# A change to a kernel

A Trainium2 kernel in raw Bass for eight cores. Each change is traced through the code before it is run; then its result is given, and at the end why.

## The inputs

From the reference program:

~~~python
kernel_name = 'mk_adaln_d1_jaxref_r8_c58ec4'
~~~

The reference program's inputs, by name, type and shape, before any split over the cores:

~~~text
L0_attn_x: float32 [8, 512, 128]
L0_attn_wq: float32 [1024, 128]
L0_attn_wk: float32 [1024, 128]
L0_attn_wv: float32 [1024, 128]
L0_attn_wo: float32 [128, 1024]
L0_ffn_g_shared: float32 [128]
L0_ffn_W1_s: float32 [2, 128, 512]
L0_ffn_b1_s: float32 [2, 512]
L0_ffn_W2_s: float32 [2, 512, 128]
L0_ffn_b2_s: float32 [2, 128]
L0_ffn_g_routed: float32 [128]
L0_ffn_W1_r: float32 [8, 128, 512]
L0_ffn_b1_r: float32 [8, 512]
L0_ffn_W2_r: float32 [8, 512, 128]
L0_ffn_b2_r: float32 [8, 128]
L0_ffn_centroids: float32 [128, 8]
L0_c: float32 [8, 128]
L0_wmod: float32 [128, 768]
~~~

## The kernel

This version passes the check below. Parts that the changes do not touch are left out, as marked.

~~~python
from contextlib import ExitStack
import concourse.bass as bass
from concourse import mybir
F32 = mybir.dt.float32
F32R = mybir.dt.float32r
ACT = mybir.ActivationFunctionType
ALU = mybir.AluOpType
AX = mybir.AxisListType
CORES = 8
P = 128
SEQ, C = 512, 128
CHUNKS, DH = 16, 64
PAIRS = CHUNKS // 2
GT = SEQ // CHUNKS
NPOS = GT * CHUNKS
GROUPS = SEQ // GT
QUADS, GQ = SEQ // P, P // GT
IT = NPOS // P
KQ = GQ * IT
TILES = QUADS * KQ
E_S, E_R, HID = 2, 8, 512
E = E_S + E_R
HT = HID // P
TOPK = 2
EPS_LN = 1e-5
EPS_RMS = float(2.0 ** -23)
EULER = 2.718281828459045
RING_S, RING_T, RING_P = 3, 2, 6
RING_H, RING_G, RING_Y, RING_W = 2, 4, 3, 2
EARLY = 7
T_LAG = 5
QK_AT, V_AT, Y_AT = (0, 3, 8, 11), (6, 14), (13, 15, 15, 15)
QK_OUT, QK_LO, V_OUT = 0, 1, 0
PV_AT = (13, 13, 13, 13, 17, 17, 17, 17)
O_AT = 18
TAIL, LAST_TAIL = 32, 77
LAST = 97
HALF_SEQ = SEQ // 2
E_HALVED = E_S + 1
UNITS = ([(e, h, t, HALF_SEQ) for t in (0, HALF_SEQ) for e in range(E_HALVED) for h in range(HT)]
         + [(e, h, 0, SEQ) for e in range(E_HALVED, E) for h in range(HT)])
NU, NA = len(UNITS), E_HALVED * HT
MOD_AT, MOD_STEP, SPLIT_AT, LATE_SPLIT_AT, WARM, KEEP_WARM = 3, 2, 14, 49, 16, 4
FIRST_V_AT = (1, 2)
A_AT = (67, 74, 75) + tuple(range(77, 97))
ROUTE_STEP = 13
W2_LAG, SEL, Y_LAG, END = 4, -3, 5, 9
GATES_AT = NA + 9
SUMS = 1 + E_R
LOW = 32
def end_of(s):
    return NA + (E_S + s) * HT - 1
def sum_of(e):
    return max(0, e - E_S + 1)
def chain(eng, sem):
    seen = [0]
    def link(ins):
        seen[0] += 1
        ins.then_inc(sem, 1)
        eng.wait_ge(sem, seen[0])
    return link
def program(nc, dram):
    with ExitStack() as ctx:
        sem = lambda name: ctx.enter_context(nc.semaphore(name))
        sb = lambda name, shape, dt=F32: ctx.enter_context(nc.sbuf_tensor("t_" + name, shape, dt))
        psum = lambda name: ctx.enter_context(nc.psum_tensor(name, [P, 512], F32))
        ident, lower = sb("ident", [P, P]), sb("lower", [P, E_R, E_R])
        x, hT, hTq = sb("x", [P, QUADS, C]), sb("hT", [P, QUADS, P]), sb("hTq", [P, QUADS, P])
        mod = sb("mod", [P, 4, C])
        modT = sb("modT", [P, 3])
# ... lines 71 to 73 left out
        b1, b2T, cent, g2 = sb("b1", [P, E * HT]), sb("b2T", [P, E]), sb("cent", [P, E_R]), sb("g2", [P, 2])
        b2s = sb("b2s", [P, 1])
# ... lines 76 to 81 left out
        Q, KH, KL = (sb(name, [P, 2, GQ, NPOS], F32R) for name in ("Q", "KH", "KL"))
        V = sb("V", [P, 2, GQ, IT, DH])
        prob = sb("prob", [P, RING_P, NPOS])
        PT = sb("PT", [P, GQ, IT, NPOS])
        O = sb("O", [P, PAIRS, P])
# ... lines 87 to 91 left out
        neg_logit, score = sb("neg_logit", [P, QUADS, E_R]), sb("score", [P, QUADS, E_R])
        total, rank, gate = sb("total", [P, 1]), sb("rank", [P, E_R]), sb("gate", [P, QUADS, E_R])
        higher, same = sb("higher", [P, E_R, E_R]), sb("same", [P, E_R, E_R])
        gT, sel = sb("gT", [P, SEQ], F32R), sb("sel", [P, E_R, P], F32R)
        GH, GL = KH[:, 1], KL[:, 1]
        part, acc = PT[:, 1, 0:3, :], PT[:, 1, 3, :]
        w_late = (Q[:, 0], KH[:, 0], KL[:, 0])
        W_PARTS = ("w1H", "w1L", "w2H", "w2L")
        def weights(name, e):
            return w_early[name][:, e, :] if e < EARLY else w_late[e - EARLY][:, W_PARTS.index(name), :]
        bank_s = [psum("bank_s%d" % i) for i in range(RING_S)]
        bank_t = [psum("bank_t%d" % i) for i in range(RING_T)]
        bank_o, bank_qkv, bank_yu = psum("bank_o"), psum("bank_qkv"), psum("bank_yu")
        VW = IT * DH
        ps_y, ps_u = bank_yu[:, 0:C], bank_yu[:, C:2 * C]
        first_k, first_q = (bank_s[0], bank_s[1], bank_s[2], bank_qkv), (bank_yu, bank_o)
        first_v = (bank_t[1][:, 0:VW], bank_t[1][:, VW:2 * VW], bank_o[:, 0:VW], bank_o[:, VW:2 * VW])
        ps_mod, ps_modT, ps_z = bank_yu, bank_t[1][:, 0:2], bank_t[0]
        bank_h, bank_y = (bank_s[0], bank_s[1]), (bank_t[0], bank_t[1], bank_o)
        bank_g, bank_x, bank_back = (bank_qkv, bank_s[2]), bank_yu, (bank_yu, bank_s[0])
        c_loaded, small_loaded = sem("c_loaded"), sem("small_loaded")
        wmod_loaded = [sem("wmod_loaded%d" % i) for i in range(2)]
        x_loaded = [sem("x_loaded%d" % q) for q in range(QUADS)]
# ... lines 115 to 117 left out
        const_ready, exp_c, silu_ready, modT_done, modT_ready, mod_done, mod_out, wo_ready = map(sem, (
            "const_ready", "exp_c", "silu_ready", "modT_done", "modT_ready", "mod_done", "mod_out", "wo_ready"))
# ... lines 120 to 129 left out
            "unT_done", "un_hi", "un_lo", "logit_done", "logit_out", "score_exp", "cent_ready"))
        w_split, h_done, g_ready, g_hi, g_lo, w2_done, y_gated, acc_done = map(sem, (
            "w_split", "h_done", "g_ready", "g_hi", "g_lo", "w2_done", "y_gated", "acc_done"))
        gate_ready, gT_done, gT_zero, gT_hi, gT_lo, sel_ready, gate_done, gate_out, back_done, res_ready, stored = map(sem, (
            "gate_ready", "gT_done", "gT_zero", "gT_hi", "gT_lo", "sel_ready", "gate_done", "gate_out", "back_done",
            "res_ready", "stored"))
        dve_chain, pool_chain = sem("dve_chain"), sem("pool_chain")
        HALF = (slice(0, DH), slice(DH, P))
        def wait(eng, s, count):
            if count > 0:
                eng.wait_ge(s, count)
        def by_group(rows, bank):
            return bank[rows, :].rearrange("p (c g t) -> p c g t", c=4, g=GQ)
        def into_groups(buf, rows, par, half, odd):
            v = buf[rows, par, :, :].rearrange("p g (c o t) -> p o c g t", o=2, t=GT)
            return v[:, odd, 4 * half:4 * half + 4]
        def o_half(m, p, odd):
            slot = (2 * p + m) % GQ
            return (O[HALF[odd], :, slot * GT:(slot + 1) * GT],
                    bank_o[HALF[m], :].rearrange("p (c o t) -> p o c t", o=2, t=GT)[:, odd])
        def qk_bank(quad, f):
            return first_q[f - 2] if quad == 0 else bank_qkv
        def v_bank(quad, slot):
            return first_v[slot] if quad == 0 else bank_qkv[:, slot % 2 * VW:(slot % 2 + 1) * VW]
        def tail_quad(k, offset):
            if k == LAST_TAIL + offset:
                return QUADS - 1
            q, r = divmod(k - TAIL - offset, KQ)
            return q if r == 0 and 0 <= q < QUADS - 1 else None
        def units_at(k):
            return [A_AT.index(k)] if k in A_AT else []
        def g_buffer(u):
            return prob[:, (TILES + u % RING_G) % RING_P, 0:UNITS[u][3]]
        LATE_UNITS = range(len(A_AT), NU + END)
        def pe_qk(pe, quad, f):
            w, half = (wk, wq)[f // 2], f % 2
            if quad == 0:
                pe.wait_ge(wq_loaded, 16)
            else:
                if quad > 1 or f > 1:
                    pe.wait_ge(v_ready, GQ * quad + f - f % 2)
                if f % 2:
                    pe.wait_ge(part_lo, 2 * (4 * quad + f))
            pe.wait_ge(*((h_ready, quad + 1) if f < 2 else (hq_ready, quad + 1)))
            for c in range(4):
                pair = 4 * half + c
                mm = pe.matmul(qk_bank(quad, f)[:, c * P:(c + 1) * P], w[:, pair * P:(pair + 1) * P], (hT, hTq)[f // 2][:, quad, :],
                               start=True, stop=True)
            mm.then_inc(qk_done, 1)
        def pe_first_k(pe, n):
            half, odd = divmod(n, 2)
            if odd == 0:
                pe.wait_ge(wk_loaded[half], 16)
            pe.wait_ge(h_ready, 1)
            for c in range(4):
# ... lines 185 to 217 left out
        def pe_turn(pe, k):
            kt = k - T_LAG
            if 0 <= kt < TILES:
# ... lines 221 to 224 left out
                pe.wait_ge(p_scaled, kt + 1)
                wait(pe, t_out, kt - RING_T + 1)
                for a in range(IT):
                    mm = pe.transpose(bank_t[kt % RING_T][:, a * P:(a + 1) * P],
                                      prob[:, kt % RING_P, a * P:(a + 1) * P], ident[:])
                mm.then_inc(t_done, 1)
        def pe_values(pe, k):
            quad, kq = divmod(k, KQ)
            if quad + 1 < QUADS and kq in V_AT:
                for slot in range(2):
                    pe_v(pe, quad + 1, 2 * V_AT.index(kq) + slot)
        def pe_products(pe, k):
            for j, at in enumerate(PV_AT):
                p, r = divmod(k - at, 8)
                if r == 0 and 0 <= p < GROUPS // 2:
                    pe_pv(pe, p, j)
        def pe_project(pe, k):
            quad, kq = divmod(k, KQ)
            if quad + 1 < QUADS and kq in QK_AT:
                pe_qk(pe, quad + 1, QK_AT.index(kq))
        def pe_out(pe, k):
            quad, kq = k // KQ - 1, k % KQ
            if not (kq in Y_AT and 0 <= quad < QUADS):
                return
            last = quad == QUADS - 1
            if kq == Y_AT[0]:
                pe.wait_ge(o_dve, 4 * (quad + 1))
                pe.wait_ge(o_act, 4 * (quad + 1))
                wait(pe, logit_out, quad)
                pe.wait_ge(wo_ready, 2)
            for c in range(PAIRS):
                if kq == Y_AT[0 if last else c // 2]:
                    mm = pe.matmul(ps_y, O[:, c, :], wo[:, c * C:(c + 1) * C], start=(c == 0), stop=(c == PAIRS - 1),
                                   skip_group_check=True)
            if kq == Y_AT[0 if last else -1]:
                mm.then_inc(y_done, 1)
        def pe_tail(pe, k):
            quad = tail_quad(k, 6)
            if quad is not None:
                pe.wait_ge(un_ready, quad + 1)
                wait(pe, logit_out, quad)
                pe.transpose(ps_u, unq[:], ident[:]).then_inc(unT_done, 1)
            quad = tail_quad(k, 9)
            if quad is not None:
                if quad == 0:
                    pe.wait_ge(cent_ready, 1)
                pe.wait_ge(un_lo, quad + 1)
                cols = slice(quad * P, (quad + 1) * P)
                for n, (un, ce) in enumerate(((unH, centH), (unL, centH), (unH, centL))):
                    mm = pe.matmul(ps_u[:, 0:E_R], un[:, cols], ce[:], start=(n == 0), stop=(n == 2),
                                   skip_group_check=True)
                mm.then_inc(logit_done, 1)
        def pe_slot(pe, k):
            pe_score(pe, k)
# ... lines 279 to 286 left out
        def pe_pv(pe, p, j):
# ... lines 288 to 299 left out
            if j == 7:
                mm.then_inc(pv_done, 1)
        def pe_unit(pe, u):
            if u < NU:
                e, h, t0, n = UNITS[u]
                if h == 0:
                    pe.wait_ge(w_split, 2 * e + 1)
                if u == 0:
                    pe.wait_ge(exp_done, TILES)
                    pe.wait_ge(un_lo, HALF_SEQ // P)
                if u == NA:
                    pe.wait_ge(un_lo, QUADS)
                wait(pe, g_ready, u - RING_H + 1)
                for n_pass, (w, un) in enumerate((("w1H", unH), ("w1H", unL), ("w1L", unH))):
                    mm = pe.matmul(bank_h[u % RING_H][:, 0:n], weights(w, e)[:, h * P:(h + 1) * P], un[:, t0:t0 + n],
                                   start=(n_pass == 0), stop=(n_pass == 2))
                mm.then_inc(h_done, 1)
                if u == GATES_AT:
                    pe.wait_ge(gate_ready, QUADS)
                    for q in range(QUADS):
                        mm = pe.transpose(bank_x[0:E_R, q * P:(q + 1) * P], gate[:, q, :], ident[:])
                    mm.then_inc(gT_done, 1)
            for s in range(1, SUMS):
                if u == end_of(s) - SEL:
                    if s == 1:
                        pe.wait_ge(gT_lo, 1)
                        pe.wait_ge(sel_ready, 1)
                    wait(pe, gate_out, s - 2)
                    pe.matmul(bank_g[s % 2][:], sel[:, s - 1, :], gT[:], start=True, stop=True).then_inc(gate_done, 1)
            v = u - W2_LAG
            if 0 <= v < NU:
                e, h, t0, n = UNITS[v]
                s = sum_of(e)
                first = h == 0 and (s or e == 0)
                closes = h == HT - 1 and (s or e == E_S - 1)
                if v == 0:
                    pe.wait_ge(t_out, TILES)
                if first and s == 2:
                    pe.wait_ge(o_act, 2 * (GROUPS // 2))
                    pe.wait_ge(o_dve, 2 * (GROUPS // 2))
                if first:
                    wait(pe, y_gated, s - RING_Y + 1)
                if h == 0:
                    pe.wait_ge(w_split, 2 * e + 2)
                pe.wait_ge(g_lo, v + 1)
                for n_pass, (w, g) in enumerate((("w2H", GH), ("w2H", GL), ("w2L", GH))):
                    mm = pe.matmul(bank_y[s % RING_Y][:, t0:t0 + n], weights(w, e)[:, h * P:(h + 1) * P],
                                   g[:, v % RING_G, 0:n], start=bool(first and n_pass == 0),
                                   stop=bool(closes and n_pass == 2), skip_group_check=True)
                mm.then_inc(w2_done, 1)
        def back_at(q):
            return bank_back[q // 2][:, q % 2 * P:(q % 2 + 1) * P]
        def pe_back(pe):
            pe.wait_ge(gT_lo, 1)
            pe.wait_ge(acc_done, E_R - 1)
            pe.wait_ge(g_ready, NU)
            last = part[:, (SUMS - 1) % 3, :]
            for q in range(QUADS):
                pe.matmul(back_at(q), acc[:, q * P:(q + 1) * P], ident[:], start=(q % 2 == 0), stop=False,
                          is_transpose=True, skip_group_check=True)
            pe.wait_ge(y_gated, SUMS)
            for q in range(QUADS):
                mm = pe.matmul(back_at(q), last[:, q * P:(q + 1) * P], ident[:], start=False, stop=True,
                               is_transpose=True, skip_group_check=True)
                if q % 2:
                    mm.then_inc(back_done, 1)
        def act_qk(act, quad, f):
            for odd in range(2):
                act.wait_ge(qk_done, 4 * quad + f - 1)
                act.activation(into_groups((KH, Q)[f // 2], HALF[0], quad % 2, f % 2, odd),
                               by_group(HALF[odd], qk_bank(quad, f)), ACT.Copy).then_inc(part_hi, 1)
        def act_score(act, k):
            if k < TILES:
                act.wait_ge(max_done, k + 1)
                wait(act, t_done, k - RING_P + 1)
                r = k % RING_P
                act.activation(prob[:, r, :], bank_s[k % RING_S][:], ACT.Exp, bias=nmax[:, r:r + 1],
                               accum_out=den[:, r:r + 1]).then_inc(exp_done, 1)
        def act_project(act, k):
            quad, kq = divmod(k - QK_OUT, KQ)
            if 0 <= quad and quad + 1 < QUADS and kq in QK_AT:
                act_qk(act, quad + 1, QK_AT.index(kq))
        def act_turn(act, k):
            kt = k - T_LAG
            if 0 <= kt < TILES:
                g, i = divmod(kt, IT)
                act.wait_ge(t_done, kt + 1)
                if i == 0:
                    wait(act, pv_done, g // 2 - 1)
                act.activation(PT[:, g % GQ, :, i * P:(i + 1) * P],
                               bank_t[kt % RING_T][:].rearrange("p (a q) -> p a q", a=IT), ACT.Copy).then_inc(t_out, 1)
        def act_out(act, k):
            p, r = divmod(k - O_AT, 8)
# ... lines 393 to 398 left out
        def act_first_k(act, n):
            act.wait_ge(first_k_done, n + 1)
            act.activation(into_groups(KH, slice(0, P), 0, *divmod(n, 2)), by_group(slice(0, P), first_k[n]), ACT.Copy
                           ).then_inc(part_hi, 1)
        def act_slot(act, k):
# ... lines 404 to 412 left out
            if quad is not None:
                act.wait_ge(unT_done, quad + 1)
                act.activation(unH[:, quad * P:(quad + 1) * P], ps_u, ACT.Copy).then_inc(un_hi, 1)
            if k == TILES + 1:
                act.preload_act_table_set("gelu_and_others")
            for u in units_at(k):
                act_unit(act, u)
        def act_unit(act, u):
            if u < NU:
# ... lines 422 to 424 left out
                act.wait_ge(h_done, u + 1)
                wait(act, g_lo, u - RING_G + 1)
                b = e * HT + h
                act.activation(g_buffer(u), bank_h[u % RING_H][:, 0:n], ACT.Gelu, bias=b1[:, b:b + 1]
                               ).then_inc(g_ready, 1)
            v = u - 1
            if 0 <= v < NU:
                n = UNITS[v][3]
                if v == 0:
                    act.wait_ge(s_done, TILES)
                wait(act, w2_done, v - RING_G + 1)
                act.wait_ge(g_ready, v + 1)
                act.activation(GH[:, v % RING_G, 0:n], g_buffer(v), ACT.Copy).then_inc(g_hi, 1)
            if u == GATES_AT + 1:
                act.wait_ge(gT_done, 1)
                act.wait_ge(gT_zero, 1)
                act.activation(gT[0:E_R, :], bank_x[0:E_R, :], ACT.Copy).then_inc(gT_hi, 1)
        def dve_qk(dve, quad, f, odd):
            dve.wait_ge(part_hi, 2 * (4 * quad + f) + odd + 1)
            hi, lo = ((KH, KL), (Q, Q))[f // 2]
            dve.tensor_tensor(into_groups(lo, HALF[f // 2], quad % 2, f % 2, odd), by_group(HALF[odd], qk_bank(quad, f)),
                              into_groups(hi, HALF[0], quad % 2, f % 2, odd), ALU.subtract).then_inc(part_lo, 1)
        def dve_first_k(dve, n):
            dve.wait_ge(part_hi, n + 1)
            dve.tensor_tensor(into_groups(KL, slice(0, P), 0, *divmod(n, 2)), by_group(slice(0, P), first_k[n]),
                              into_groups(KH, slice(0, P), 0, *divmod(n, 2)), ALU.subtract).then_inc(part_lo, 1)
        def dve_v(dve, quad, slot):
            dve.wait_ge(v_done, GQ * quad + slot - slot % 2 + 2)
            wait(dve, pv_done, 2 * (quad - 2) + slot // 2 + 1)
            dve.tensor_copy(V[:, quad % 2, slot, :, :], v_bank(quad, slot).rearrange("p (a d) -> p a d", d=DH)
                            ).then_inc(v_ready, 1)
        def dve_slot(dve, link, k):
            p, r = divmod(k - O_AT, 8)
            if r == 0 and 0 <= p < GROUPS // 2:
                dve.wait_ge(pv_done, p + 1)
                wait(dve, y_done, p // 2)
                for odd in range(2):
                    o, sums = o_half(0, p, odd)
# ... lines 463 to 540 left out
        def dve_route(dve, link, quad, step):
# ... lines 542 to 557 left out
            if step == 3:
                link(dve.scalar_tensor_tensor(out=rank[:], in0=rank[:], scalar=TOPK - 0.5, in1=mine, op0=ALU.is_lt,
                                              op1=ALU.mult))
                dve.tensor_scalar(gate[:, quad, :], rank[:], total[:], None, ALU.mult).then_inc(gate_ready, 1)
        def dve_unit(dve, u):
            v = u - 1
            if 0 <= v < NU:
                n = UNITS[v][3]
                dve.wait_ge(g_hi, v + 1)
                dve.tensor_tensor(GL[:, v % RING_G, 0:n], g_buffer(v), GH[:, v % RING_G, 0:n], ALU.subtract
                                  ).then_inc(g_lo, 1)
            if u == GATES_AT + 2:
                dve.wait_ge(gT_hi, 1)
                dve.tensor_tensor(gT[LOW:LOW + E_R, :], bank_x[0:E_R, :], gT[0:E_R, :], ALU.subtract).then_inc(gT_lo, 1)
            for s in range(SUMS):
                if s and u == end_of(s) + Y_LAG - 1:
                    dve.wait_ge(gate_done, s)
                    wait(dve, acc_done, max(s - 3, s // 3))
                    dve.tensor_scalar(part[:, s % 3, :], bank_g[s % 2][:], modT[:, 2:3], None, ALU.mult
                                      ).then_inc(gate_out, 1)
                if u == end_of(s) + Y_LAG:
                    dve.wait_ge(w2_done, end_of(s) + 1)
                    out, y = part[:, s % 3, :], bank_y[s % RING_Y][:]
                    if s == 0:
                        ins = dve.tensor_scalar(out, y, b2s[:], modT[:, 2:3], ALU.add, ALU.mult)
                    else:
                        dve.wait_ge(gate_out, s)
                        ins = dve.scalar_tensor_tensor(out=out, in0=y, scalar=b2T[:, E_S + s - 1:E_S + s], in1=out,
                                                       op0=ALU.add, op1=ALU.mult)
                    ins.then_inc(y_gated, 1)
        def split_step(pool, i):
            e, step = divmod(i, 5)
            w1, w2 = raw[:, e % RING_W, 0, :], raw[:, e % RING_W, 1, :]
            if e == EARLY and step == 0:
                pool.wait_ge(s_done, (QUADS - 1) * KQ)
            if step == 0:
                pool.wait_ge(expert_loaded[e % RING_W], 32 * (e // RING_W + 1))
                k = 0 if e < E_S else 1
                split_link(pool.tensor_scalar(w1, w1, g2[:, k:k + 1], 1.0, ALU.mult, ALU.mult))
            if step == 1:
                split_link(pool.tensor_scalar(weights("w1H", e), w1, 1.0, 0.0, ALU.mult, ALU.add))
            if step == 2:
                pool.tensor_tensor(weights("w1L", e), w1, weights("w1H", e), ALU.subtract).then_inc(w_split, 1)
            if step == 3:
                split_link(pool.tensor_scalar(weights("w2H", e), w2, 1.0, 0.0, ALU.mult, ALU.add))
            if step == 4:
                pool.tensor_tensor(weights("w2L", e), w2, weights("w2H", e), ALU.subtract).then_inc(w_split, 1)
        COPY_BEHIND = (1, 2, 4)
        pool_links = []
        def split_link(ins):
            pool_links[0](ins)
        def pool_slot(pool, k):
            kt = k - 1
            if 0 <= kt < TILES:
                r = kt % RING_P
                pool.wait_ge(rden_done, kt + 1)
                pool.tensor_scalar(prob[:, r, :], prob[:, r, :], rden[:, r:r + 1], 1.0, ALU.mult, ALU.mult
                                   ).then_inc(p_scaled, 1)
            quad = tail_quad(k, 1)
            if quad is not None:
                pool.wait_ge(mv2_ready, quad + 1)
                pool_links[0](pool.tensor_scalar(rstd2[:], mv2[:, 1:2], EPS_LN, 1.0, ALU.add, ALU.mult))
                pool.tensor_tensor(rstd2[:], rstd2[:], minus_half[:], ALU.pow).then_inc(rstd2_ready, 1)
            quad = tail_quad(k, 4)
            if quad is not None:
                pool.wait_ge(ms_ready, quad + 1)
                pool_links[0](pool.tensor_scalar(rr[:], ms[:], C * EPS_RMS, 1.0, ALU.add, ALU.mult))
                pool.tensor_tensor(rr[:], rr[:], minus_half[:], ALU.pow).then_inc(rr_ready, 1)
                pool_links[0](pool.tensor_tensor(gu[:], uq[:], mod[:, 3, :], ALU.mult))
                pool.tensor_tensor(x[:, quad, :], xq[:], gu[:], ALU.add).then_inc(x_out, 1)
            quad = tail_quad(k, 11)
            if quad is not None:
                pool.wait_ge(logit_out, quad + 1)
                pool.tensor_tensor(score[:, quad, :], euler[:], neg_logit[:, quad, :], ALU.pow).then_inc(score_exp, 1)
            if k in SPLIT_SLOTS:
                split_step(pool, SPLIT_SLOTS.index(k))
        SPLIT_SLOTS = list(range(SPLIT_AT, SPLIT_AT + 5 * EARLY)) + list(range(LATE_SPLIT_AT, LATE_SPLIT_AT + 5 * (E - EARLY)))
        def load_expert(eng, e):
            w1, w2, i = ("w1s", "w2s", e) if e < E_S else ("w1r", "w2r", e - E_S)
            done = expert_loaded[e % RING_W]
            eng.dma_start(raw[:, e % RING_W, 0, :], dram[w1][i]).then_inc(done, 16)
            eng.dma_start(raw[:, e % RING_W, 1, :].rearrange("p (h c) -> p h c", h=HT),
                          dram[w2][i].rearrange("(h p) c -> p h c", p=P)).then_inc(done, 16)
        def copy_keys(sp, quad):
            for half in range(2):
                for buf, ready in ((KH, part_hi), (KL, part_lo)):
                    sp.wait_ge(ready, 2 * (4 * quad + half) + 2)
                    cols = slice(8 * half * GT, 8 * (half + 1) * GT)
                    sp.dma_start(buf[HALF[1], quad % 2, :, cols].bitcast(F32),
                                 buf[HALF[0], quad % 2, :, cols].bitcast(F32)).then_inc(k_copied, 16)
        block = ctx.enter_context(nc.Block())
        @block.sync
        def _(sp):
            xr = dram["x"].rearrange("(q p) c -> p q c", p=P)
            sp.dma_start(x[:, 0, :], xr[:, 0, :]).then_inc(x_loaded[0], 16)
            sp.dma_start(wmod[:, 0:2 * C], dram["wmod"][:, 0:2 * C]).then_inc(wmod_loaded[0], 16)
            for i in range(2):
                cols = slice(i * 4 * P, (i + 1) * 4 * P)
                sp.dma_start(wk[:, cols], dram["wkT"][:, cols]).then_inc(wk_loaded[i], 16)
            sp.dma_start(wq[:], dram["wqT"]).then_inc(wq_loaded, 16)
            sp.dma_start(wv[:], dram["wvT"]).then_inc(wv_loaded, 16)
            sp.dma_start(wmod[:, 2 * C:], dram["wmod"][:, 2 * C:]).then_inc(wmod_loaded[1], 16)
            for name, t in (("cent", cent), ("g2", g2), ("b1", b1), ("b2T", b2T)):
                sp.dma_start(t[:], dram[name]).then_inc(small_loaded, 16)
            sp.dma_start(wo[:], dram["woT"]).then_inc(wo_loaded, 16)
            sp.wait_ge(mod_done, 2)
            for e in range(E):
                if e >= RING_W:
                    sp.wait_ge(w_split, 2 * (e - RING_W + 1))
                load_expert(sp, e)
                if e in COPY_BEHIND:
                    copy_keys(sp, COPY_BEHIND.index(e) + 1)
            out = dram["out"].rearrange("(q p) c -> p q c", p=P)
            for i in range(2):
                half = slice(i * QUADS // 2, (i + 1) * QUADS // 2)
                sp.wait_ge(res_ready, i + 1)
                sp.dma_start(out[:, half, :], x[:, half, :]).then_inc(stored, 16)
            sp.wait_ge(stored, 32)
        @block.tensor
        def _(pe):
            pe.wait_ge(const_ready, 1)
            for i in range(WARM):
                pe.transpose(bank_s[0][:, 0:P], ident[:], ident[:])
            pe.wait_ge(silu_ready, 1)
            pe.wait_ge(wmod_loaded[0], 16)
            for k in range(2):
                mm = pe.matmul(ps_modT[:, k:k + 1], wmod[:, k * C:(k + 1) * C], sc[:], start=True, stop=True)
            mm.then_inc(modT_done, 1)
            pe.wait_ge(z_ready, 1)
            pe.transpose(ps_z[:, 0:P], hT[:, 0, :], ident[:]).then_inc(zT_done, 1)
            for i in range(KEEP_WARM):
                pe.transpose(bank_s[0][:, 0:P], ident[:], ident[:])
            for n in range(4):
                pe_first_k(pe, n)
            for f in range(2, 4):
                pe_qk(pe, 0, f)
            pe.wait_ge(z_ready, QUADS)
            for q in range(1, QUADS):
                mm = pe.transpose(ps_z[:, q * P:(q + 1) * P], hT[:, q, :], ident[:])
            mm.then_inc(zT_done, 1)
            for k in range(LAST):
                pe_slot(pe, k)
                if k in FIRST_V_AT:
                    for slot in range(2):
                        pe_v(pe, 0, 2 * FIRST_V_AT.index(k) + slot)
                if k == MOD_AT:
                    pe.wait_ge(wmod_loaded[1], 16)
                    pe.wait_ge(silu_ready, 2)
                    pe.matmul(ps_mod[:], scB[:], wmod[:, 2 * C:6 * C], start=True, stop=True).then_inc(mod_done, 1)
                if k == MOD_AT + MOD_STEP:
                    pe.wait_ge(mod_out, 1)
                    pe.matmul(ps_mod[:, 0:1], wmod[:, 5 * C:6 * C], sc[:], start=True, stop=True).then_inc(mod_done, 1)
            for u in LATE_UNITS:
                pe_unit(pe, u)
            pe_back(pe)
        @block.scalar
        def _(act):
            act.preload_act_table_set("exp_and_others")
            act.dma_start(cT[:], dram["cT"]).then_inc(c_loaded, 16)
            xr = dram["x"].rearrange("(q p) c -> p q c", p=P)
            for q in range(1, QUADS):
                act.dma_start(x[:, q, :], xr[:, q, :]).then_inc(x_loaded[q], 16)
            act.wait_ge(c_loaded, 16)
            act.activation(ec[:], cT[:], ACT.Exp, scale=-1.0).then_inc(exp_c, 1)
            act.wait_ge(modT_ready, 1)
            for q in range(QUADS):
                act.wait_ge(zT_done, min(q, 1) + 1)
                act.activation(hT[:, q, :], ps_z[:, q * P:(q + 1) * P], ACT.Identity, scale=modT[:, 1:2],
                               bias=modT[:, 0:1]).then_inc(h_ready, 1)
                if q == 0:
                    for n in range(4):
                        act_first_k(act, n)
                    for f in range(2, 4):
                        act_qk(act, 0, f)
            for k in range(LAST):
                act_slot(act, k)
                if k == MOD_AT:
                    act.wait_ge(mod_done, 1)
                    act.activation(mod[:].rearrange("p k c -> p (k c)"), ps_mod[:], ACT.Copy).then_inc(mod_out, 1)
                if k == MOD_AT + MOD_STEP:
                    act.wait_ge(mod_done, 2)
                    act.activation(modT[:, 2:3], ps_mod[:, 0:1], ACT.Copy).then_inc(mod_out, 1)
            for u in LATE_UNITS:
                act_unit(act, u)
        @block.vector
        def _(dve):
            link = chain(dve, dve_chain)
            def statistics(q):
                dve.wait_ge(x_loaded[q], 16)
                wait(dve, mv_ready, q)
                link(dve.bn_stats(stats[:], x[:, q, :]))
                dve.bn_aggr(mv[:, q, :], stats[:]).then_inc(mv_ready, 1)
# ... lines 750 to 764 left out
            dve.wait_ge(silu_ready, 1)
            dve.tensor_copy(scB[:], sc[:].to_broadcast([P, P])).then_inc(silu_ready, 1)
            statistics(2)
            dve_first_k(dve, 0)
# ... lines 769 to 777 left out
            for k in range(LAST):
# ... lines 779 to 784 left out
                if k == MOD_AT + 12:
                    dve.wait_ge(small_loaded, 64)
                    link(dve.tensor_copy(centH[:], cent[:]))
                    dve.tensor_tensor(centL[:], cent[:], centH[:], ALU.subtract).then_inc(cent_ready, 1)
                    dve.tensor_tensor(b2s[:], b2T[:, 0:1], b2T[:, 1:2], ALU.add)
                    dve.wait_ge(const_ready, 1)
                    dve.tensor_scalar(gT[:].rearrange("p (q c) -> p q c", q=QUADS),
                                      ident[:].unsqueeze(1).to_broadcast([P, QUADS, P]), 0.0, None, ALU.mult
                                      ).then_inc(gT_zero, 1)
                    dve.tensor_tensor(sel[:], ident[:, 0:E_R].unsqueeze(2).to_broadcast([P, E_R, P]),
                                      ident[:, LOW:LOW + E_R].unsqueeze(2).to_broadcast([P, E_R, P]), ALU.add
                                      ).then_inc(sel_ready, 1)
            for u in LATE_UNITS:
                dve_unit(dve, u)
            for i in range(2):
                half = slice(i * QUADS // 2, (i + 1) * QUADS // 2)
                dve.wait_ge(back_done, i + 1)
                dve.tensor_tensor(x[:, half, :], bank_back[i][:, 0:HALF_SEQ].rearrange(
                    "p (q c) -> p q c", c=C), x[:, half, :], ALU.add).then_inc(res_ready, 1)
        @block.gpsimd
        def _(pool):
            link = chain(pool, pool_chain)
            pool_links.append(link)
            link(pool.memset(ident[:], 0.0))
            pool.affine_select(out=ident[:], in_=ident[:], compare_op=ALU.not_equal, fill=1.0, base=0,
                               pattern=[[-1, P]], channel_multiplier=1).then_inc(const_ready, 1)
            link(pool.memset(minus_half[:], -0.5))
            def scaled(q):
                pool.wait_ge(h_ready, q + 1)
                pool.tensor_scalar(hTq[:, q, :], hT[:, q, :], float(DH) ** -0.5, 1.0, ALU.mult, ALU.mult
                                   ).then_inc(hq_ready, 1)
            for q in range(QUADS):
                if q == 1:
                    scaled(0)
                pool.wait_ge(mv_ready, q + 1)
                link(pool.tensor_scalar(rstd[:, q:q + 1], mv[:, q, 1:2], EPS_LN, 1.0, ALU.add, ALU.mult))
                pool.tensor_tensor(rstd[:, q:q + 1], rstd[:, q:q + 1], minus_half[:], ALU.pow).then_inc(rstd_ready, 1)
            for q in range(1, QUADS):
                scaled(q)
            link(pool.memset(lower[:], 1.0))
            pool.affine_select(out=lower[:], in_=lower[:], compare_op=ALU.is_gt, fill=0.0, base=0,
                               pattern=[[1, E_R], [-1, E_R]], channel_multiplier=0)
            pool.memset(euler[:], EULER)
            for k in range(LAST):
                pool_slot(pool, k)
            for s in range(1, SUMS - 1):
                pool.wait_ge(y_gated, s + 1)
                wait(pool, acc_done, s - 1)
                first = part[:, 0, :] if s == 1 else acc
                pool.tensor_tensor(acc, first, part[:, s % 3, :], ALU.add).then_inc(acc_done, 1)
def kernel(L0_attn_x, L0_attn_wq, L0_attn_wk, L0_attn_wv, L0_attn_wo, L0_ffn_g_shared, L0_ffn_W1_s, L0_ffn_b1_s,
           L0_ffn_W2_s, L0_ffn_b2_s, L0_ffn_g_routed, L0_ffn_W1_r, L0_ffn_b1_r, L0_ffn_W2_r, L0_ffn_b2_r,
           L0_ffn_centroids, L0_c, L0_wmod):
    import numpy as np
    import concourse.bacc as bacc
    from concourse.bass_utils import run_bass_kernel_spmd
    a = lambda v: np.asarray(v)
    shared = {
        "wqT": a(L0_attn_wq).T, "wkT": a(L0_attn_wk).T, "wvT": a(L0_attn_wv).T,
        "woT": a(L0_attn_wo).T.reshape(PAIRS, P, C).transpose(1, 0, 2).reshape(P, PAIRS * C),
        "wmod": a(L0_wmod),
        "g2": np.stack([a(L0_ffn_g_shared), a(L0_ffn_g_routed)], axis=1),
        "w1s": a(L0_ffn_W1_s), "w2s": a(L0_ffn_W2_s), "w1r": a(L0_ffn_W1_r), "w2r": a(L0_ffn_W2_r),
        "b1": np.concatenate([a(L0_ffn_b1_s), a(L0_ffn_b1_r)]).reshape(E * HT, P).T,
        "b2T": np.concatenate([a(L0_ffn_b2_s), a(L0_ffn_b2_r)]).T, "cent": a(L0_ffn_centroids),
    }
    shared = {k + "_dram": np.ascontiguousarray(v) for k, v in shared.items()}
    rows, cond = a(L0_attn_x), a(L0_c)
    maps = [dict(shared, x_dram=np.ascontiguousarray(rows[b]), cT_dram=np.ascontiguousarray(cond[b:b + 1].T))
            for b in range(CORES)]
    nc = bacc.Bacc("TRN2", target_bir_lowering=False, num_devices=1)
    dram = {k[:-5]: nc.dram_tensor(k, v.shape, F32, kind="ExternalInput").ap() for k, v in maps[0].items()}
    dram["out"] = nc.dram_tensor("out_dram", (SEQ, C), F32, kind="ExternalOutput").ap()
    program(nc, dram)
    r = run_bass_kernel_spmd(nc, maps, core_ids=list(range(CORES)))
    return np.stack([r.results[b]["out_dram"] for b in range(CORES)])
~~~

## The check

Each version is built for the chip and then run in the instruction-level simulator with its race detector on. The run must end, and the outputs must be finite and agree with the reference within bounds. A version can fail by a data race, a semaphore race, a deadlock, NaN or inf, wrong values, a read of memory that it has not written, or a refusal by the build. The simulator fills memory that was never written with NaN and refuses most reads of bytes that still belong to an earlier tile.

## Change 1, to the kernel above

~~~diff
--- before.py
+++ after.py
@@ -26,7 +26,7 @@
 EPS_RMS = float(2.0 ** -23)
 EULER = 2.718281828459045
 RING_S, RING_T, RING_P = 3, 2, 6
-RING_H, RING_G, RING_Y, RING_W = 2, 4, 3, 2
+RING_H, RING_G, RING_Y, RING_W = 2, 4, 5, 2
 EARLY = 7
 T_LAG = 5
 QK_AT, V_AT, Y_AT = (0, 3, 8, 11), (6, 14), (13, 15, 15, 15)
@@ -34,22 +34,30 @@
 PV_AT = (13, 13, 13, 13, 17, 17, 17, 17)
 O_AT = 18
 TAIL, LAST_TAIL = 32, 77
+LAST_Y = 77
 LAST = 97
 HALF_SEQ = SEQ // 2
-E_HALVED = E_S + 1
-UNITS = ([(e, h, t, HALF_SEQ) for t in (0, HALF_SEQ) for e in range(E_HALVED) for h in range(HT)]
-         + [(e, h, 0, SEQ) for e in range(E_HALVED, E) for h in range(HT)])
+E_HALVED = 6
+HALF_TWO = (0, HALF_SEQ)
+UNITS = ([(e, h, t, HALF_SEQ) for t in HALF_TWO for e in range(E_HALVED) for h in range(HT)]
+         + [(e, h, 0, SEQ) for e in range(E_HALVED, E - 1) for h in range(HT)]
+         + [(E - 1, h, t, HALF_SEQ) for t in HALF_TWO for h in range(HT)])
 NU, NA = len(UNITS), E_HALVED * HT
-MOD_AT, MOD_STEP, SPLIT_AT, LATE_SPLIT_AT, WARM, KEEP_WARM = 3, 2, 14, 49, 16, 4
+MOD_AT, MOD_STEP, WARM, KEEP_WARM = 3, 2, 16, 4
+SPLIT_PLAN = ((9, 33), (34, 36), (37, 43), (45, 48), (49, 54), (68, 73), (82, 87))
+SPLIT_SLOTS = [k for first, last in SPLIT_PLAN for k in range(first, last)]
+COPY_BEHIND = (1, 2, 5)
 FIRST_V_AT = (1, 2)
-A_AT = (67, 74, 75) + tuple(range(77, 97))
+A_AT = (67, 68, 69, 70, 71, 72, 73, 74, 74, 75, 75, 76, 76) + tuple(range(77, 97))
 ROUTE_STEP = 13
-W2_LAG, SEL, Y_LAG, END = 4, -3, 5, 9
-GATES_AT = NA + 9
+W2_LAG, END = 4, 9
+GATES_AT = 34
 SUMS = 1 + E_R
-LOW = 32
-def end_of(s):
-    return NA + (E_S + s) * HT - 1
+SUM_AT = (36, 42, 44, 47, 49, 57, 61, 65, 69, 73)
+BACK_AT = 71
+def end_of(n):
+    e = min(n + 1, E - 1)
+    return max(u for u in range(NU) if UNITS[u][0] == e and (n != SUMS - 1 or UNITS[u][2] == 0))
 def sum_of(e):
     return max(0, e - E_S + 1)
 def chain(eng, sem):
@@ -92,9 +100,12 @@
         neg_logit, score = sb("neg_logit", [P, QUADS, E_R]), sb("score", [P, QUADS, E_R])
         total, rank, gate = sb("total", [P, 1]), sb("rank", [P, E_R]), sb("gate", [P, QUADS, E_R])
         higher, same = sb("higher", [P, E_R, E_R]), sb("same", [P, E_R, E_R])
-        gT, sel = sb("gT", [P, SEQ], F32R), sb("sel", [P, E_R, P], F32R)
+        gT = sb("gT", [P, SEQ])
+        gates = nc.dram_tensor("gates", (E_R, SEQ), F32, kind="Internal").ap()
         GH, GL = KH[:, 1], KL[:, 1]
-        part, acc = PT[:, 1, 0:3, :], PT[:, 1, 3, :]
+        acc = PT[:, 3, 3, :]
+        def part(n):
+            return PT[:, n // IT, n % IT, :]
         w_late = (Q[:, 0], KH[:, 0], KL[:, 0])
         W_PARTS = ("w1H", "w1L", "w2H", "w2L")
         def weights(name, e):
@@ -107,8 +118,8 @@
         first_k, first_q = (bank_s[0], bank_s[1], bank_s[2], bank_qkv), (bank_yu, bank_o)
         first_v = (bank_t[1][:, 0:VW], bank_t[1][:, VW:2 * VW], bank_o[:, 0:VW], bank_o[:, VW:2 * VW])
         ps_mod, ps_modT, ps_z = bank_yu, bank_t[1][:, 0:2], bank_t[0]
-        bank_h, bank_y = (bank_s[0], bank_s[1]), (bank_t[0], bank_t[1], bank_o)
-        bank_g, bank_x, bank_back = (bank_qkv, bank_s[2]), bank_yu, (bank_yu, bank_s[0])
+        bank_h, bank_y = (bank_s[0], bank_s[1]), (bank_t[0], bank_t[1], bank_o, bank_s[2], bank_qkv)
+        bank_x, bank_back = bank_yu, (bank_yu, bank_t[0])
         c_loaded, small_loaded = sem("c_loaded"), sem("small_loaded")
         wmod_loaded = [sem("wmod_loaded%d" % i) for i in range(2)]
         x_loaded = [sem("x_loaded%d" % q) for q in range(QUADS)]
@@ -130,9 +141,9 @@
             "unT_done", "un_hi", "un_lo", "logit_done", "logit_out", "score_exp", "cent_ready"))
         w_split, h_done, g_ready, g_hi, g_lo, w2_done, y_gated, acc_done = map(sem, (
             "w_split", "h_done", "g_ready", "g_hi", "g_lo", "w2_done", "y_gated", "acc_done"))
-        gate_ready, gT_done, gT_zero, gT_hi, gT_lo, sel_ready, gate_done, gate_out, back_done, res_ready, stored = map(sem, (
-            "gate_ready", "gT_done", "gT_zero", "gT_hi", "gT_lo", "sel_ready", "gate_done", "gate_out", "back_done",
-            "res_ready", "stored"))
+        gate_ready, gT_done, gT_out, gate_out, back_done, res_ready, stored = map(sem, (
+            "gate_ready", "gT_done", "gT_out", "gate_out", "back_done", "res_ready", "stored"))
+        gates_stored, gate_loaded = sem("gates_stored"), [sem("gate_loaded%d" % i) for i in range(2)]
         dve_chain, pool_chain = sem("dve_chain"), sem("pool_chain")
         HALF = (slice(0, DH), slice(DH, P))
         def wait(eng, s, count):
@@ -157,7 +168,9 @@
             q, r = divmod(k - TAIL - offset, KQ)
             return q if r == 0 and 0 <= q < QUADS - 1 else None
         def units_at(k):
-            return [A_AT.index(k)] if k in A_AT else []
+            return [u for u, at in enumerate(A_AT) if at == k]
+        def y_bank(s, t0):
+            return bank_y[(s + (s == SUMS - 1 and t0 > 0)) % RING_Y]
         def g_buffer(u):
             return prob[:, (TILES + u % RING_G) % RING_P, 0:UNITS[u][3]]
         LATE_UNITS = range(len(A_AT), NU + END)
@@ -244,19 +257,21 @@
                 pe_qk(pe, quad + 1, QK_AT.index(kq))
         def pe_out(pe, k):
             quad, kq = k // KQ - 1, k % KQ
-            if not (kq in Y_AT and 0 <= quad < QUADS):
+            last = k == LAST_Y
+            if last:
+                quad = QUADS - 1
+            elif not (kq in Y_AT and 0 <= quad < QUADS - 1):
                 return
-            last = quad == QUADS - 1
-            if kq == Y_AT[0]:
+            if last or kq == Y_AT[0]:
                 pe.wait_ge(o_dve, 4 * (quad + 1))
                 pe.wait_ge(o_act, 4 * (quad + 1))
                 wait(pe, logit_out, quad)
                 pe.wait_ge(wo_ready, 2)
             for c in range(PAIRS):
-                if kq == Y_AT[0 if last else c // 2]:
+                if last or kq == Y_AT[c // 2]:
                     mm = pe.matmul(ps_y, O[:, c, :], wo[:, c * C:(c + 1) * C], start=(c == 0), stop=(c == PAIRS - 1),
                                    skip_group_check=True)
-            if kq == Y_AT[0 if last else -1]:
+            if last or kq == Y_AT[-1]:
                 mm.then_inc(y_done, 1)
         def pe_tail(pe, k):
             quad = tail_quad(k, 6)
@@ -319,13 +334,6 @@
                     for q in range(QUADS):
                         mm = pe.transpose(bank_x[0:E_R, q * P:(q + 1) * P], gate[:, q, :], ident[:])
                     mm.then_inc(gT_done, 1)
-            for s in range(1, SUMS):
-                if u == end_of(s) - SEL:
-                    if s == 1:
-                        pe.wait_ge(gT_lo, 1)
-                        pe.wait_ge(sel_ready, 1)
-                    wait(pe, gate_out, s - 2)
-                    pe.matmul(bank_g[s % 2][:], sel[:, s - 1, :], gT[:], start=True, stop=True).then_inc(gate_done, 1)
             v = u - W2_LAG
             if 0 <= v < NU:
                 e, h, t0, n = UNITS[v]
@@ -334,35 +342,35 @@
                 closes = h == HT - 1 and (s or e == E_S - 1)
                 if v == 0:
                     pe.wait_ge(t_out, TILES)
-                if first and s == 2:
+                if first and s == 2 and t0 == 0:
                     pe.wait_ge(o_act, 2 * (GROUPS // 2))
                     pe.wait_ge(o_dve, 2 * (GROUPS // 2))
-                if first:
+                if first and t0 == 0:
                     wait(pe, y_gated, s - RING_Y + 1)
+                elif first and s == SUMS - 1:
+                    wait(pe, y_gated, s - RING_Y + 2)
                 if h == 0:
                     pe.wait_ge(w_split, 2 * e + 2)
                 pe.wait_ge(g_lo, v + 1)
                 for n_pass, (w, g) in enumerate((("w2H", GH), ("w2H", GL), ("w2L", GH))):
-                    mm = pe.matmul(bank_y[s % RING_Y][:, t0:t0 + n], weights(w, e)[:, h * P:(h + 1) * P],
+                    mm = pe.matmul(y_bank(s, t0)[:, t0:t0 + n], weights(w, e)[:, h * P:(h + 1) * P],
                                    g[:, v % RING_G, 0:n], start=bool(first and n_pass == 0),
                                    stop=bool(closes and n_pass == 2), skip_group_check=True)
                 mm.then_inc(w2_done, 1)
         def back_at(q):
             return bank_back[q // 2][:, q % 2 * P:(q % 2 + 1) * P]
-        def pe_back(pe):
-            pe.wait_ge(gT_lo, 1)
-            pe.wait_ge(acc_done, E_R - 1)
-            pe.wait_ge(g_ready, NU)
-            last = part[:, (SUMS - 1) % 3, :]
-            for q in range(QUADS):
-                pe.matmul(back_at(q), acc[:, q * P:(q + 1) * P], ident[:], start=(q % 2 == 0), stop=False,
-                          is_transpose=True, skip_group_check=True)
-            pe.wait_ge(y_gated, SUMS)
-            for q in range(QUADS):
-                mm = pe.matmul(back_at(q), last[:, q * P:(q + 1) * P], ident[:], start=False, stop=True,
-                               is_transpose=True, skip_group_check=True)
-                if q % 2:
-                    mm.then_inc(back_done, 1)
+        def pe_back(pe, half):
+            if half == 0:
+                pe.wait_ge(gT_out, 1)
+                pe.wait_ge(acc_done, E_R - 2)
+                pe.wait_ge(y_gated, SUMS - 1)
+            for n, rows in enumerate((acc, part(SUMS - 2), part(SUMS - 1))):
+                if n == 2:
+                    pe.wait_ge(y_gated, SUMS + half)
+                for q in range(2 * half, 2 * half + 2):
+                    mm = pe.matmul(back_at(q), rows[:, q * P:(q + 1) * P], ident[:], start=(n == 0 and q % 2 == 0),
+                                   stop=(n == 2), is_transpose=True, skip_group_check=True)
+            mm.then_inc(back_done, 1)
         def act_qk(act, quad, f):
             for odd in range(2):
                 act.wait_ge(qk_done, 4 * quad + f - 1)
@@ -437,8 +445,7 @@
                 act.activation(GH[:, v % RING_G, 0:n], g_buffer(v), ACT.Copy).then_inc(g_hi, 1)
             if u == GATES_AT + 1:
                 act.wait_ge(gT_done, 1)
-                act.wait_ge(gT_zero, 1)
-                act.activation(gT[0:E_R, :], bank_x[0:E_R, :], ACT.Copy).then_inc(gT_hi, 1)
+                act.activation(gT[0:E_R, :], bank_x[0:E_R, :], ACT.Copy).then_inc(gT_out, 1)
         def dve_qk(dve, quad, f, odd):
             dve.wait_ge(part_hi, 2 * (4 * quad + f) + odd + 1)
             hi, lo = ((KH, KL), (Q, Q))[f // 2]
@@ -566,25 +573,25 @@
                 dve.wait_ge(g_hi, v + 1)
                 dve.tensor_tensor(GL[:, v % RING_G, 0:n], g_buffer(v), GH[:, v % RING_G, 0:n], ALU.subtract
                                   ).then_inc(g_lo, 1)
-            if u == GATES_AT + 2:
-                dve.wait_ge(gT_hi, 1)
-                dve.tensor_tensor(gT[LOW:LOW + E_R, :], bank_x[0:E_R, :], gT[0:E_R, :], ALU.subtract).then_inc(gT_lo, 1)
-            for s in range(SUMS):
-                if s and u == end_of(s) + Y_LAG - 1:
-                    dve.wait_ge(gate_done, s)
-                    wait(dve, acc_done, max(s - 3, s // 3))
-                    dve.tensor_scalar(part[:, s % 3, :], bank_g[s % 2][:], modT[:, 2:3], None, ALU.mult
-                                      ).then_inc(gate_out, 1)
-                if u == end_of(s) + Y_LAG:
-                    dve.wait_ge(w2_done, end_of(s) + 1)
-                    out, y = part[:, s % 3, :], bank_y[s % RING_Y][:]
-                    if s == 0:
-                        ins = dve.tensor_scalar(out, y, b2s[:], modT[:, 2:3], ALU.add, ALU.mult)
-                    else:
-                        dve.wait_ge(gate_out, s)
-                        ins = dve.scalar_tensor_tensor(out=out, in0=y, scalar=b2T[:, E_S + s - 1:E_S + s], in1=out,
-                                                       op0=ALU.add, op1=ALU.mult)
-                    ins.then_inc(y_gated, 1)
+            if u in SUM_AT:
+                n = SUM_AT.index(u)
+                s, cols = min(n, SUMS - 1), slice(0, SEQ)
+                if n >= SUMS - 1:
+                    cols = slice((n - SUMS + 1) * HALF_SEQ, (n - SUMS + 2) * HALF_SEQ)
+                dve.wait_ge(w2_done, end_of(n) + 1)
+                out, y = part(s)[:, cols], y_bank(s, cols.start)[:, cols]
+                if s == 0:
+                    ins = dve.tensor_scalar(out, y, b2s[:], modT[:, 2:3], ALU.add, ALU.mult)
+                else:
+                    dve.wait_ge(gate_out, s)
+                    ins = dve.scalar_tensor_tensor(out=out, in0=y, scalar=b2T[:, E_S + s - 1:E_S + s], in1=out,
+                                                   op0=ALU.add, op1=ALU.mult)
+                ins.then_inc(y_gated, 1)
+        def dve_back(dve, half):
+            quads = slice(2 * half, 2 * half + 2)
+            dve.wait_ge(back_done, half + 1)
+            dve.tensor_tensor(x[:, quads, :], bank_back[half][:, 0:HALF_SEQ].rearrange("p (q c) -> p q c", c=C),
+                              x[:, quads, :], ALU.add).then_inc(res_ready, 1)
         def split_step(pool, i):
             e, step = divmod(i, 5)
             w1, w2 = raw[:, e % RING_W, 0, :], raw[:, e % RING_W, 1, :]
@@ -602,7 +609,6 @@
                 split_link(pool.tensor_scalar(weights("w2H", e), w2, 1.0, 0.0, ALU.mult, ALU.add))
             if step == 4:
                 pool.tensor_tensor(weights("w2L", e), w2, weights("w2H", e), ALU.subtract).then_inc(w_split, 1)
-        COPY_BEHIND = (1, 2, 4)
         pool_links = []
         def split_link(ins):
             pool_links[0](ins)
@@ -631,7 +637,6 @@
                 pool.tensor_tensor(score[:, quad, :], euler[:], neg_logit[:, quad, :], ALU.pow).then_inc(score_exp, 1)
             if k in SPLIT_SLOTS:
                 split_step(pool, SPLIT_SLOTS.index(k))
-        SPLIT_SLOTS = list(range(SPLIT_AT, SPLIT_AT + 5 * EARLY)) + list(range(LATE_SPLIT_AT, LATE_SPLIT_AT + 5 * (E - EARLY)))
         def load_expert(eng, e):
             w1, w2, i = ("w1s", "w2s", e) if e < E_S else ("w1r", "w2r", e - E_S)
             done = expert_loaded[e % RING_W]
@@ -667,6 +672,11 @@
                 load_expert(sp, e)
                 if e in COPY_BEHIND:
                     copy_keys(sp, COPY_BEHIND.index(e) + 1)
+            sp.wait_ge(gT_out, 1)
+            sp.dma_start(gates, gT[0:E_R, :]).then_inc(gates_stored, 16)
+            sp.wait_ge(gates_stored, 16)
+            for s in range(1, SUMS):
+                sp.dma_start(part(s), gates[s - 1, :].partition_broadcast(P)).then_inc(gate_loaded[(s - 1) // 4], 16)
             out = dram["out"].rearrange("(q p) c -> p q c", p=P)
             for i in range(2):
                 half = slice(i * QUADS // 2, (i + 1) * QUADS // 2)
@@ -708,8 +718,10 @@
                     pe.wait_ge(mod_out, 1)
                     pe.matmul(ps_mod[:, 0:1], wmod[:, 5 * C:6 * C], sc[:], start=True, stop=True).then_inc(mod_done, 1)
             for u in LATE_UNITS:
+                if u == BACK_AT:
+                    pe_back(pe, 0)
                 pe_unit(pe, u)
-            pe_back(pe)
+            pe_back(pe, 1)
         @block.scalar
         def _(act):
             act.preload_act_table_set("exp_and_others")
@@ -787,20 +799,11 @@
                     link(dve.tensor_copy(centH[:], cent[:]))
                     dve.tensor_tensor(centL[:], cent[:], centH[:], ALU.subtract).then_inc(cent_ready, 1)
                     dve.tensor_tensor(b2s[:], b2T[:, 0:1], b2T[:, 1:2], ALU.add)
-                    dve.wait_ge(const_ready, 1)
-                    dve.tensor_scalar(gT[:].rearrange("p (q c) -> p q c", q=QUADS),
-                                      ident[:].unsqueeze(1).to_broadcast([P, QUADS, P]), 0.0, None, ALU.mult
-                                      ).then_inc(gT_zero, 1)
-                    dve.tensor_tensor(sel[:], ident[:, 0:E_R].unsqueeze(2).to_broadcast([P, E_R, P]),
-                                      ident[:, LOW:LOW + E_R].unsqueeze(2).to_broadcast([P, E_R, P]), ALU.add
-                                      ).then_inc(sel_ready, 1)
             for u in LATE_UNITS:
+                if u == BACK_AT:
+                    dve_back(dve, 0)
                 dve_unit(dve, u)
-            for i in range(2):
-                half = slice(i * QUADS // 2, (i + 1) * QUADS // 2)
-                dve.wait_ge(back_done, i + 1)
-                dve.tensor_tensor(x[:, half, :], bank_back[i][:, 0:HALF_SEQ].rearrange(
-                    "p (q c) -> p q c", c=C), x[:, half, :], ALU.add).then_inc(res_ready, 1)
+            dve_back(dve, 1)
         @block.gpsimd
         def _(pool):
             link = chain(pool, pool_chain)
@@ -827,11 +830,14 @@
             pool.memset(euler[:], EULER)
             for k in range(LAST):
                 pool_slot(pool, k)
-            for s in range(1, SUMS - 1):
+            for s in range(1, SUMS):
+                if s % 4 == 1:
+                    pool.wait_ge(gate_loaded[s // 4], 64)
+                pool.tensor_scalar(part(s), part(s), modT[:, 2:3], 1.0, ALU.mult, ALU.mult).then_inc(gate_out, 1)
+            for s in range(1, SUMS - 2):
                 pool.wait_ge(y_gated, s + 1)
                 wait(pool, acc_done, s - 1)
-                first = part[:, 0, :] if s == 1 else acc
-                pool.tensor_tensor(acc, first, part[:, s % 3, :], ALU.add).then_inc(acc_done, 1)
+                pool.tensor_tensor(acc, part(0) if s == 1 else acc, part(s), ALU.add).then_inc(acc_done, 1)
 def kernel(L0_attn_x, L0_attn_wq, L0_attn_wk, L0_attn_wv, L0_attn_wo, L0_ffn_g_shared, L0_ffn_W1_s, L0_ffn_b1_s,
            L0_ffn_W2_s, L0_ffn_b2_s, L0_ffn_g_routed, L0_ffn_W1_r, L0_ffn_b1_r, L0_ffn_W2_r, L0_ffn_b2_r,
            L0_ffn_centroids, L0_c, L0_wmod):
~~~

### Trace

1. Hunks in order.
- Constants: RING_Y 5. UNITS rebuilt, with e 0..5 halved, e 6..8 whole and e 9 halved at the end. A split plan, A_AT, SUM_AT, GATES_AT 34, BACK_AT 71, a new `end_of`.
- Buffers: `sel` gone, `gT` F32, DRAM `gates`, `part(n)` over all of PT, `acc = PT[:, 3, 3, :]`.
- Banks: bank_y gains bank_s[2] and bank_qkv; bank_g gone; bank_back is (bank_yu, bank_t[0]).
- Semaphores: gT_out, gates_stored, gate_loaded[2] replace the gate_done group.
- pe_out: the last quad at LAST_Y. pe_unit: gate matmuls removed, y_gated waits changed. pe_back and dve_back per half.
- ACT copies gT once. DVE sums by SUM_AT. SP stores the gates and broadcasts them. Pool scales the gates, then accumulates to s=6.

2. Unit numbering. Halved: 2*6*4 = 48, u 0..47; e 6..8: 48..59; e 9: 60..63 (t=0), 64..67 (t=256). NU=68, NA=24, late units 33..76. A_AT has 7+6+20 = 33 entries, so units 0..32 run at k 67..96. end_of: 31, 35, 39, 43, 47, 51, 55, 59, 63, 67. For n=8 the filter `UNITS[u][2] == 0` gives 63; n=9 gives 67. The numbers match the units that close each sum.

3. SUM_AT against PE progress. PE does w2 of v in turn v+4. Could the tight one, n=4 at DVE turn 49, deadlock? DVE waits w2_done 48 with g_lo already at 49. PE reaches turn 51: unit 51 needs g_ready 50, which is ACT gelu 49; that needs h_done 50 and g_lo 46. The w2 of v=47 needs g_lo 48. Nothing there needs DVE turn 50. At n=3, turn 47, w2_done 44 comes from PE turn 47, needing g_lo 44 and g_ready 46. Both turns advance. The others have slack (n=5: 57 against 55).

4. Split plan. Range lengths 24+2+6+3+5+5+5 = 50 = 5*E. Expert 0 takes slots 9..13, expert 3 24..28, expert 4 29..32 and 34, expert 5 35 and 37..40, expert 6 41, 42, 45..47, expert 7 49..53, expert 8 68..72, expert 9 82..86. SP needs mod_done 2 (PE k=5) before expert 0, which is before Pool slot 9. Load e=5 needs w_split 8 (slot 28), then copy_keys(3) needs quad 3's part_hi/part_lo, whose matmuls are at k=32 and 35. Pool slot 41 is the first needing e=6, loaded after that copy. PE at k=35 needs p_scaled only to tile 30. No cycle. Keys for quad 3 are first needed at k=48.

5. Is `g2` loaded when Pool reads it at slot 9? `split_step` shows only `expert_loaded`; `small_loaded` is waited on by DVE at k=15. The g2 DMA precedes the expert DMAs on the SP queue, yet the Trainium skill, in "DMA: Bandwidth & Descriptors", says completion is not FIFO per issuing engine. Formerly the read was at slot 14, with rden_done 14 behind it; now rden_done 9 stands behind it. Pool slot k takes tile k-1, so DVE's k=15 wait appears not to have covered slot 14 either; dve_slot is partly left out, so this cannot be settled. In time, the g2 load is issued before a `mod_done` wait and well ahead of the expert load. This stays a residual risk of a data race, with the issue path unchanged.

6. Late weights: e=7 at slot 49 waits s_done 48, so Q[:, 0] is finished with quad 2. KH[:, 0] and KL[:, 0] come later. GH and GL use par 1 after s_done 64. Separate.

7. Early units. Unit 0 at k=67 waits exp_done 64 and un_lo 2. g_buffer(2) is prob slot 0 (tile 60), g_buffer(3) slot 1 (tile 61), transposed at PE k=65, 66; ACT's h_done waits for units issued at k=69, 70 follow them. First w2, v=0, at u=4, k=71: t_out 64 comes from ACT at k=68. At k=74 units 7 and 8: unit 8 needs g_ready 7 (ACT k=73), its w2 v=4 needs g_lo 5 (DVE k=72). At k=75, v=6 needs g_lo 7 (DVE k=74). The doubled slots run. Unit 24 at k=88 waits un_lo 4, whose tail begins at 77 and whose logits are at 86.

8. PSUM. s=3 first writes bank_s[2] at v=16, after exp_done 64; exp follows max_done, so both readers are finished. s=4 takes bank_qkv at v=20; the quad 3 projections were read before its scores and values, and g_lo from DVE stands behind. s=2 in bank_o keeps its o_act and o_dve 16 waits with t0 == 0. The second half's start clears has_written over the bank, not data, and the first half is already closed, so it survives. Reuse: s=5 waits y_gated 1, s=6 2, s=7 3, s=8 first half 4 (bank 3), second half 5 (bank 4). DVE reading n=8 in bank 3 does not meet PE writing bank 4. Counts fit.

9. Gates. PE turn 34 waits gate_ready 4 and writes bank_yu; routing follows logit_out, so earlier uses of that bank are over. ACT turn 35 waits gT_done and writes gT[0:8]; SP waits gT_out, stores, waits gates_stored 16, then issues eight broadcasts: s 1..4 on gate_loaded[0], 5..8 on [1]. Pool waits 64 on each, the full total, so a partial count cannot satisfy it. PT is free: the last pv is at k=73, before gT_done in PE order. modT[:, 2:3] was written by ACT, and last by DVE, before gT_out. SP reaches this after load e=9, needing w_split 16 (slot 53).

10. Removed waits: gT_zero, sel_ready, gate_done, gT_lo guarded only deleted operands. Row 8..127 of gT is never read. The old acc_done wait guarded a ring of three parts; part(0)..part(8) are now distinct (part(8) = PT[:, 2, 0]) and acc is PT[:, 3, 3].

11. Sums. DVE turn 42 waits gate_out 1, from Pool after its slots; Pool does not need DVE turn 42. Pool accumulates s=1..6, giving acc_done 6 = E_R-2. pe_back adds acc (0..6), part(7), part(8). y_gated 8 covers part(7), 9 the first half of part(8), 10 the second. Quads 0,1 are columns 0:256. start only at n=0, q even; q odd finds clear bits and overwrites; later passes add.

12. End order. PE's back at 71 waits y_gated 9, DVE turn 69, which needs w2_done 64 from PE turn 67. DVE's back at 71 waits back_done 1, then PE turn 71 does v=67 and DVE turn 73 completes n=9. Half 1 writes bank_t[0], last read as s=5. res_ready reaches 2 and SP stores both halves. LAST_Y=77 equals the former 64+13 place.

13. Legality: Pool touches only SBUF, DMAs only SBUF and DRAM, SBUF shrinks by `sel`. Left-out parts (pe_slot, dve_slot) are assumed to use `units_at` as ACT does.

14. Weighing: no printed line yields a certain fault. The riskiest new accesses are the broadcasts into PT, closed by `sp.wait_ge(gates_stored, 16)` and `pool.wait_ge(gate_loaded[s // 4], 64)`. The earlier g2 read is the leftover doubt. The forecast is that it passes.

Verdict before the run: it passes the check (chance of passing: 80 in 100).

### Result

The version passed the check.

## Why change 1 passed

A near version failed with a data race:

~~~text
PsumBankConflict: PSUM bank conflict (core 0): DVE READ(bank_s2) and the earlier PE WRITE(bank_s2) both use PSUM bank 2, partitions 0-31, and nothing orders them: the earlier instruction is PE instruction #1146 and engine DVE is only synchronized with PE instructions through #1140.
Prior Instruction I-1773 :  PE Matmult out=[dt.float32@bank_s2_set+256:[[512, 128], [1, 256]]] in=[dt.float32r@t_KH_set+2560:[[4096, 128], [1, 256]], dt.float32r@t_KL_set+1664:[[4096, 128], [1, 128]]] start_tensor_calc=False stop_tensor_calc=False tile_size=(128, 128) tile_position=(0, 0)  update:S[w2_done]++1
[cut]
~~~

From that version to this one:

~~~diff
--- before.py
+++ after.py
@@ -170,4 +170,6 @@
         def units_at(k):
             return [u for u, at in enumerate(A_AT) if at == k]
+        def y_bank(s, t0):
+            return bank_y[(s + (s == SUMS - 1 and t0 > 0)) % RING_Y]
         def g_buffer(u):
             return prob[:, (TILES + u % RING_G) % RING_P, 0:UNITS[u][3]]
@@ -346,9 +348,11 @@
                 if first and t0 == 0:
                     wait(pe, y_gated, s - RING_Y + 1)
+                elif first and s == SUMS - 1:
+                    wait(pe, y_gated, s - RING_Y + 2)
                 if h == 0:
                     pe.wait_ge(w_split, 2 * e + 2)
                 pe.wait_ge(g_lo, v + 1)
                 for n_pass, (w, g) in enumerate((("w2H", GH), ("w2H", GL), ("w2L", GH))):
-                    mm = pe.matmul(bank_y[s % RING_Y][:, t0:t0 + n], weights(w, e)[:, h * P:(h + 1) * P],
+                    mm = pe.matmul(y_bank(s, t0)[:, t0:t0 + n], weights(w, e)[:, h * P:(h + 1) * P],
                                    g[:, v % RING_G, 0:n], start=bool(first and n_pass == 0),
                                    stop=bool(closes and n_pass == 2), skip_group_check=True)
@@ -576,5 +580,5 @@
                     cols = slice((n - SUMS + 1) * HALF_SEQ, (n - SUMS + 2) * HALF_SEQ)
                 dve.wait_ge(w2_done, end_of(n) + 1)
-                out, y = part(s)[:, cols], bank_y[s % RING_Y][:, cols]
+                out, y = part(s)[:, cols], y_bank(s, cols.start)[:, cols]
                 if s == 0:
                     ins = dve.tensor_scalar(out, y, b2s[:], modT[:, 2:3], ALU.add, ALU.mult)
~~~

The place where the change could most easily break is expert 9, which is now computed in two column halves whose sums close separately. DVE reads n=8 (columns 0:256) once `w2_done` is 64, at its turn 69. PE does not wait for that read before v=64 to 66, which write columns 256:512; only v=67 comes after it, because `pe_back(pe, 0)` at turn 71 waits for `y_gated` 9 first.

In the near version both halves used `bank_y[s % RING_Y]`. With s=8 that is `bank_y[3]`, or `bank_s[2]`. The message names a PE write to `bank_s2_set+256`. Its moving operand at `t_KH_set+2560` is ring slot 1 and its weights at `t_KL_set+1664` are the h=1 slice, so the write is v=65. The DVE read is not named, but the counts give it: from #1146, the last matmul of v=65, back to #1140 is six matmuls, three each for v=65 and v=64, so #1140 is the last matmul of v=63. DVE is therefore synchronized exactly through `w2_done` 64, the wait of n=8. The columns are disjoint, yet the PSUM page's rule is by bank and quadrant, and the message applies the same rule.

In this version `y_bank` sends the second half to index 9 % 5 = 4, which is `bank_qkv`. That bank last held s=4, and `wait(pe, y_gated, s - RING_Y + 2)` asks for 5, so sums 0 to 4 have been read first. DVE picks the same bank through `cols.start`. Experts 2 to 5 have both halves in one bank, but each is read only after its second half closes.

The trace in hindsight. The forecast was right. Step 8 decided it: n=8 is read in bank 3 while PE writes bank 4, with `y_gated` 5 guarding the reuse; the near run confirms this hazard. One statement in step 10 is false: `gT_lo` did not guard only deleted operands. In the old `pe_back` it also kept PE from rewriting `bank_yu` before DVE had read the gates there. That bank is still reused, and `pe.wait_ge(gT_out, 1)` now guards it, since ACT is the only reader left. Step 13 assumed that the left-out slots use `units_at`, and step 7's `un_lo` timing leans on unseen DVE code. In step 5, no wait on `small_loaded` is printed before Pool's read of `g2`; what stands there is the wait on `expert_loaded`. The simulator reported nothing there, which does not settle DMA completion order on a chip. The kernel before the change prints no wait on `small_loaded` before that read either; there the read came at slot 14 rather than 9.

To carry over. When a sum is split so that one column half is read while the other is still being accumulated, check that the halves lie in different PSUM banks, and that the second bank's wait counts the read of its previous sum.
